# A change to a kernel

A Trainium2 kernel in raw Bass. Each change is traced through the code before it is run; then its result is given, and at the end why.

## The inputs

From the reference program:

~~~python
kernel_name = 'mk_xattn_ffn_d1_seqx_r8_220e33'
~~~

The reference program's inputs, by name, type and shape:

~~~text
x: float32 [8, 256, 256]
ctx_2048: float32 [8, 64, 256]
L0_xattn_Wq: float32 [256, 256]
L0_xattn_bq: float32 [256]
L0_xattn_Wkv: float32 [256, 512]
L0_xattn_bkv: float32 [512]
L0_xattn_Wp: float32 [256, 256]
L0_xattn_bp: float32 [256]
L0_ffn_router_w: float32 [8, 256]
L0_ffn_wg: float32 [8, 256, 256]
L0_ffn_wu: float32 [8, 256, 256]
L0_ffn_wd: float32 [8, 256, 256]
~~~

## The kernel

This version passes the check below. Parts that the changes do not touch are left out, as marked.

~~~python
import concourse.bass as bass
from concourse import mybir
from contextlib import ExitStack
import math
class Signal:
    def __init__(self, sem, per_tile):
        self.sem, self.per_tile = sem, per_tile
    def value(self, tile, nth):
        register, offset = tile
        fixed = self.per_tile * offset + nth
        return fixed if register is None else register * self.per_tile + fixed
def cross_attention_moe(nc, x, ctx_t, wq, wkv, wp, biases, router, w_experts, out):
    fp32, bf16, fp16 = mybir.dt.float32, mybir.dt.bfloat16, mybir.dt.float16
    u8, i16 = mybir.dt.uint8, mybir.dt.int16
    ALU = mybir.AluOpType
    ACT = mybir.ActivationFunctionType
    AX = mybir.AxisListType
    P = 128
    TOKENS, D = x.shape
    KEYS = ctx_t.shape[1]
    EXPERTS = router.shape[2]
    HEADS = 16
    HD = D // HEADS
    DC = D // P
    KC = KEYS // P
    TILES = TOKENS // P
    PAIRS = HEADS // 2
    PARTS = 3
    BIAS_ROWS = 65
    SLOT = 64
    ROWS = PARTS * HD
    RING = 4
    LAG = 2
    ABS_SPLIT = 5
    ABS_COUNTS = (2, 2, 2, 1, 1, 1)
    WP_AT = 6
    W_FROM, W_EACH = 6, 2
    LEVELS = 255.0
    OFFSET = 1024.0
    LN_EPS = 1e-5
    Q_EPS = 1e-5
    S_EPS = 1e-8
# ... lines 43 to 45 left out
    with ctx:
        def sb(name, shape, dt):
            return ctx.enter_context(nc.sbuf_tensor(name, shape, dt))
        def pb(name, shape, dt):
            return ctx.enter_context(nc.psum_tensor(name, shape, dt))
        def sem(name):
            return ctx.enter_context(nc.semaphore(name))
        def signal(name, per_tile=1):
            return Signal(sem(name), per_tile)
# ... lines 55 to 72 left out
        w_inv = sb("w_inv", [P, 3, EXPERTS], fp32)
# ... lines 74 to 88 left out
        V = sb("V", [P, KC, D], fp16)
# ... lines 90 to 133 left out
        lnT2 = sb("lnT2", [P, DC, P], fp32)
        a_max = sb("a_max", [P, 1], fp32)
        a_step = sb("a_step", [P, 1], fp32)
        a_inv = sb("a_inv", [P, 1], fp32)
        a_q = sb("a_q", [P, D], i16)
        aT = sb("aT", [P, DC, P], i16)
        l_max = sb("l_max", [P, 1], fp32)
        l_rank = sb("l_rank", [P, EXPERTS], fp32)
        l_top = sb("l_top", [P, 1], fp32)
        mask = sb("mask", [P, EXPERTS], bf16)
        sel_t = sb("sel_t", [P, 2, EXPERTS], fp32)
        sel = sb("sel", [P, 2, 2], fp32)
        c1 = sb("c1", [P, 1], fp32)
        c2 = sb("c2", [P, 1], fp32)
        h_scale = sb("h_scale", [P, 2, 1], fp32)
        maskT = sb("maskT", [P, 2, EXPERTS, P], bf16)
        am = sb("am", [P, DC, EXPERTS, P], bf16)
        g_relu = sb("g_relu", [P, D], fp32)
        g_square = sb("g_square", [P, D], fp32)
        h = sb("h", [P, D], fp32)
        h_max = sb("h_max", [P, 1], fp32)
        h_abs = sb("h_abs", [P, 1], fp32)
        h_inv = sb("h_inv", [P, 1], fp32)
        h_mul = sb("h_mul", [P, 1], fp32)
        y_scale = sb("y_scale", [P, 2, 1], fp32)
        h_q = sb("h_q", [P, D], i16)
        h_last = sb("h_last", [P, D], bf16)
        hT = sb("hT", [P, DC, P], i16)
        hm = sb("hm", [P, DC, EXPERTS, P], bf16)
        y = sb("y", [P, 2, D], fp32)
        y_part = sb("y_part", [P, D], fp32)
# ... lines 165 to 202 left out
        reached = {e: sem(f"reached_{e}") for e in ("sp", "pool", "dve")}
# ... lines 204 to 256 left out
        aT_done = signal("aT_done", 16)
        maskT_psum = signal("maskT_psum")
        maskT_done = signal("maskT_done")
# ... lines 260 to 268 left out
        hT_done = signal("hT_done", 16)
        last_hT_psum = sem("last_hT_psum")
        hm_done = signal("hm_done", DC)
# ... lines 272 to 274 left out
        KV, QP = slice(0, 2 * D), slice(2 * D, 4 * D)
        key_banks = [a[:, :].bitcast(bf16).rearrange("p (n q) -> p n q", q=P) for a in (back, ffn, heads_out, back)]
        def shift(tile, by):
            return tile[0], tile[1] + by
        def number(tile):
            return tile[1] if tile[0] is None else None
        def exists(tile):
            return tile[0] is not None or 0 <= tile[1] < TILES
        def unit(tile, pair):
            return shift(tile, pair // PAIRS), pair % PAIRS
        def after(eng, what, tile, nth=None):
            if not exists(tile):
                return
            eng.wait_ge(what.sem, what.value(tile, what.per_tile if nth is None else nth))
        def tile_slot(tile, slots):
            return tile[1] % slots
        def parity(tile):
            return tile[1] % 2
        LOOP_FROM, LOOP_TO, LOOP_BY = 4, TILES - 4, 4
        def run(eng, body):
            for t in range(LOOP_FROM):
                body((None, t))
            with eng.Fori(0, (LOOP_TO - LOOP_FROM) // LOOP_BY) as turn:
                for i in range(LOOP_BY):
                    body((turn * LOOP_BY, LOOP_FROM + i))
            for t in range(LOOP_TO, TILES):
                body((None, t))
        block = ctx.enter_context(nc.Block())
        def carry(eng, name):
            eng.sem_inc(reached[name], 1)
        FOURTH_LAST, THIRD_LAST, NEXT_LAST, LAST = ((None, TILES - 4), (None, TILES - 3), (None, TILES - 2),
                                                    (None, TILES - 1))
        def gate_bank(t):
            if number(t) in (TILES - 2, TILES - 1):
                return scores[0][:, parity(t), :]
            return ffn[:, :]
        def mask_bank(t):
            return front_b if number(t) in (TILES - 2, TILES - 1) else back_b
        def x2_slot(t):
            return tile_slot(t, 4)
        def arrived(eng, sems, t):
            p = parity(t)
            fixed = 8 * (t[1] - p) + 16
            eng.wait_ge(sems[p], fixed if t[0] is None else t[0] * 8 + fixed)
        def by_head(a):
            return a.rearrange("p (h d) -> p h d", d=HD)
        @block.sync
        def _(sp):
            def rows(v, t):
                return v[t[1]] if t[0] is None else v[t[0] + t[1]]
            def load(into, done, t):
                sp.dma_start(into[:, parity(t), :], rows(x_v, t)).then_inc(done[parity(t)], 16)
            sp.dma_start(bias_row[:, :], biases.broadcast_to([BIAS_ROWS, 4 * D])).then_inc(got_bias, 16)
            load(x_ln, x_ln_in, (None, 0))
            sp.dma_start(wkv_sb[:, :, :], wkv.rearrange("(c p) n -> p c n", p=P)).then_inc(got_kv, 16)
            load(x_ln, x_ln_in, (None, 1))
            sp.dma_start(wp_raw[:, :, :], wp.rearrange("(c p) n -> p c n", p=P)).then_inc(got_wp, 16)
            sp.dma_start(rT[:, :, :], router.rearrange("c p e -> p c e")).then_inc(got_router, 16)
            load(x_res, x_res_in, (None, 0))
            load(x_res, x_res_in, (None, 1))
            after(sp, ln1_done, (None, 0))
            load(x_ln, x_ln_in, (None, 2))
            for c in range(DC):
                sp.wait_ge(v_int_ready, c + 1)
                sp.dma_start_transpose(V[:, :, c * P:(c + 1) * P], v_i[:, c, :]).then_inc(V_ready, 16)
            def sp_after(what, tile, nth=None):
                if exists(tile):
                    after(sp, what, tile, nth)
                    carry(sp, "sp")
            def turn_probs(t, pair):
                sp_after(exp_done, t, 2 * pair + 2)
                before, b_pair = unit(t, pair - RING)
                sp_after(pv_done, before, b_pair + 1)
                sp.dma_start_transpose(probsT[:, pair % RING, :, :],
                                       probs[:, pair % RING, :, :].rearrange("p a k -> p (a k)")) \
                    .then_inc(probsT_done[pair % RING].sem, 16)
            def store(t):
                sp_after(y_done, t)
                sp.dma_start(rows(out_v, t), y[:, parity(t), :]).then_inc(y_out[parity(t)], 16)
            def turn_input(t):
                sp_after(a_q_done, t)
                sp_after(am_done, shift(t, -1))
                sp.dma_start_transpose(aT[:, :, :], a_q[:, :]).then_inc(aT_done.sem, 16)
            def turn_hidden(t):
                sp_after(h_q_done, t)
                sp_after(hm_done, shift(t, -1))
                sp.dma_start_transpose(hT[:, :, :], h_q[:, :]).then_inc(hT_done.sem, 16)
            def tile_work(t):
                ahead, ahead2, ahead3 = shift(t, 1), shift(t, 2), shift(t, 3)
                back1, ffn1, ffn2, ffn3 = shift(t, -1), shift(t, -2), shift(t, -3), shift(t, -4)
                for u in range(PAIRS):
                    if exists(t):
                        turn_probs(t, u)
                    if u == 1 and exists(ffn2):
                        turn_hidden(ffn2)
                    if u == 4 and exists(ffn3):
                        store(ffn3)
                    if u == 4 and exists(ahead3):
                        sp_after(ln1_done, ahead)
                        load(x_ln, x_ln_in, ahead3)
                    if u == 6 and exists(ahead) and number(t) != 0:
                        sp_after(x2_done, back1)
                        load(x_res, x_res_in, ahead)
                    if u == 7 and exists(back1):
                        turn_input(back1)
            run(sp, tile_work)
            turn_hidden(THIRD_LAST)
            store(FOURTH_LAST)
# ... lines 383 to 387 left out
            for i in range(2):
                sp.wait_ge(y_out[i], 16 * (TILES // 2 + 1))
        def raw(n):
            return w_raw[:, :, n // 3, n % 3, :]
        def made(n):
            m, e = n % 3, n // 3
            return gu_w[:, :, e, m, :] if m < 2 else dn_w[:, :, e, :]
        def rounded_weights(n):
            return made(n).bitcast(i16)
        @block.scalar
        def _(act):
# ... lines 399 to 406 left out
            def weights_abs(e):
                act.wait_ge(got_experts[e], 16)
                for m in range(3):
                    if 3 * e + m:
                        act.wait_ge(w_abs_ready, 3 * e + m)
                    nc.scalar.activation(w_scratch[:, :, :], raw(3 * e + m), ACT.Abs,
                                         accum_out=w_abs[:, m, e:e + 1]).then_inc(w_abs_ready, 1)
            def from_psum(psum_ready, done, t, to, bank, func=ACT.Copy):
                after(act, psum_ready, t)
                nc.scalar.activation(to, bank, func).then_inc(done.sem, 1)
            def chunks(bank):
                return bank[:, 0:D].rearrange("p (c q) -> p c q", q=P)
            def first_norm_out(t):
                from_psum(lnT1_psum, lnT1_done, t, lnT1[:, :, :], chunks(front))
            def queries_out(t):
                after(act, scores_done, shift(t, -2))
                from_psum(qT_psum, qT_done, t, qT[:, parity(t), :, :], front_b)
            def attention_out(t):
                from_psum(attnT_psum, attnT_done, t, attnT[:, :, :], chunks(back))
            def second_norm_out(t):
                from_psum(lnT2_psum, lnT2_done, t, lnT2[:, :, :], chunks(back))
            def residual_out(t):
                after(act, y_done, shift(t, -4))
                from_psum(proj_psum, x2_done, t, x2[:, x2_slot(t), :], back[:, 0:D])
            def result_out(t):
                after(act, y_psum, t)
                after(act, y_scale_done, t)
                after(act, y_done, shift(t, -1))
                nc.scalar.activation(y_part[:, :], ffn[:, 0:D], ACT.Copy, scale=y_scale[:, parity(t), :]) \
                    .then_inc(y_part_done.sem, 1)
            def mask_out(t):
                after(act, hm_done, shift(t, -2))
                from_psum(maskT_psum, maskT_done, t, maskT[:, parity(t), :, :], mask_bank(t))
            def gate_out(t):
                from_psum(gu_psum, relu_done, t, g_relu[:, :], gate_bank(t)[:, 0:D], ACT.Relu)
                after(act, relu_done, t)
                after(act, h_done, shift(t, -1))
                nc.scalar.activation(g_square[:, :], g_relu[:, :], ACT.Square).then_inc(square_done.sem, 1)
            def exps(t, pair):
                t, pair = unit(t, pair)
                if not exists(t):
                    return
                after(act, nb_done, t, pair + 1)
                before, b_pair = unit(t, pair - RING)
                after(act, probsT_done[b_pair % RING], before, 16 * (b_pair // RING + 1))
                if pair == 0:
                    after(act, rz_done, shift(t, -2))
                i, s = pair % 2, pair % RING
                low = probs[:, s, :, :].rearrange("p a b -> p (a b)").bitcast(u8) \
                    .rearrange("p (a b two) -> p a b two", a=2, two=2)
                for j in range(2):
                    hd = 2 * pair + j
                    nc.scalar.activation(low[:, j, :, 0], scores[i][:, j, :], ACT.Exp,
                                         bias=nb[:, i, j:j + 1], scale=q_scale[:, parity(t), hd:hd + 1],
                                         accum_out=z[:, parity(t), hd:hd + 1]).then_inc(exp_done.sem, 1)
            def weights_ternary(n):
                for i in range(n + 1, n + W_EACH, 2):
                    act.wait_ge(w_scaled, i + 1)
                    nc.scalar.activation(made(i), rounded_weights(i), ACT.Sign).then_inc(w_ready_act, 1)
            first_norm_out((None, 0))
            act.wait_ge(qp_bias_cleared, 1)
# ... lines 468 to 483 left out
                if k == 1:
                    weights_abs(3)
            queries_out((None, 0))
            for e in range(4, ABS_SPLIT):
                weights_abs(e)
            act.wait_ge(probs_set, RING // 2)
            exps((None, 0), 0)
            first_norm_out((None, 1))
            def tile_work(t):
                ahead, ahead2, ahead3 = shift(t, 1), shift(t, 2), shift(t, 3)
                back1, ffn1, ffn2, ffn3 = shift(t, -1), shift(t, -2), shift(t, -3), shift(t, -4)
                for u in range(PAIRS):
                    exps(t, u + 1)
                    if t[0] is None and 0 <= 8 * t[1] + u - W_FROM - 1 < 3 * EXPERTS // W_EACH:
                        weights_ternary(W_EACH * (8 * t[1] + u - W_FROM - 1))
                    if u == 1:
                        if exists(ffn1):
                            mask_out(ffn1)
                    if u == 2:
                        if exists(back1):
                            attention_out(back1)
                        if exists(ffn3):
                            result_out(ffn3)
                    if u == 3:
                        if exists(back1):
                            residual_out(back1)
                    if u == 4:
                        if exists(ahead):
                            queries_out(ahead)
                    if u == 5:
                        if exists(ahead2):
                            first_norm_out(ahead2)
                    if u == 6:
                        if exists(ffn1):
                            gate_out(ffn1)
                        if exists(back1):
                            second_norm_out(back1)
# ... lines 521 to 530 left out
            result_out(NEXT_LAST)
            after(act, hm_done, NEXT_LAST)
            act.wait_ge(last_hT_psum, 1)
            nc.scalar.activation(hT[:, :, :], front_b[:, 0:DC, :], ACT.Copy).then_inc(hT_done.sem, 16)
            result_out(LAST)
        @block.gpsimd
        def _(pool):
            for i in range(RING // 2):
                nc.gpsimd.memset(probs[:, 2 * i:2 * i + 2, :, :], OFFSET).then_inc(probs_set, 1)
            pool.wait_ge(zero_ready, 1)
            nc.gpsimd.affine_select(out=ident[:, :], in_=ident[:, :], compare_op=ALU.not_equal, fill=1.0,
                                    base=0, pattern=[[-1, P]], channel_multiplier=1).then_inc(idents_ready, 1)
            nc.gpsimd.memset(bias3[:, QP].bitcast(fp32), 0.0).then_inc(qp_bias_cleared, 1)
            nc.gpsimd.memset(ones_b[:, :], 1.0).then_inc(ones_ready, 1)
            nc.gpsimd.memset(k_rep[:, :, :, ROWS:SLOT].rearrange("p k h s -> p (k h) s"), 0.0).then_inc(ones_ready, 1)
            nc.gpsimd.memset(q_rep[:, :, PARTS, :], 0.0).then_inc(q_rep_set, 1)
            def rstd(t, mv, mv_done, var, v_done, r, done):
                after(pool, mv_done, t)
                nc.gpsimd.tensor_tensor(var[:, :], mv[:, 1:2], eps[:, :], ALU.add).then_inc(v_done.sem, 1)
                after(pool, v_done, t)
                nc.gpsimd.tensor_tensor(r[:, :], var[:, :], minus_half[:, :], ALU.pow).then_inc(done.sem, 1)
            def rounded(t, x, x_ready, nth, inverse, q, q_read, q_done):
                after(pool, x_ready, t, nth)
                after(pool, q_read, shift(t, -1))
                carry(pool, "pool")
                nc.gpsimd.tensor_scalar(q[:, :], x[:, :], inverse[:, :], 1.0, ALU.mult, ALU.mult).then_inc(q_done.sem, 1)
            def first_rstd(t):
                rstd(t, mv1, mv1_done, var1, var1_done, rstd1, rstd1_done)
            def second_rstd(t):
                rstd(t, mv2, mv2_done, var2, var2_done, rstd2, rstd2_done)
# ... lines 561 to 576 left out
            def q_scales(t):
                after(pool, q_chain, t, 2)
                after(pool, exp_done, shift(t, -2))
                for i, scaled in enumerate((q_nscale, q_scale)):
                    nc.gpsimd.tensor_tensor(scaled[:, parity(t), :], q_step[:, :], head_scale[:, i, :],
                                            ALU.mult).then_inc(q_scale_done.sem, 1)
# ... lines 583 to 588 left out
            pool.wait_ge(qp_bias_rest, 1)
            nc.gpsimd.tensor_tensor(bias_row[:, QP], bias_r1[:, QP], bias_mid[:, QP], ALU.subtract) \
                .then_inc(qp_bias_rest, 1)
            for i in range(2):
                nc.gpsimd.memset(y[:, i, :], 0.0).then_inc(y_out[i], 16)
            q_scales((None, 0))
            bias((None, 0), 0)
            bias((None, 0), 1)
            def value_sums():
                pool.wait_ge(V_ready, 16 * DC)
                nc.gpsimd.tensor_tensor(V_half[:, :, :], V[:, 0:KC // 2, :], V[:, KC // 2:KC, :], ALU.add) \
                    .then_inc(V_half_ready, 1)
                pool.wait_ge(V_half_ready, 1)
                nc.gpsimd.tensor_tensor(V_sum[:, :], V_half[:, 0, :], V_half[:, 1, :], ALU.add) \
                    .then_inc(V_sum_ready, 1)
            def input_rounded(t):
                rounded(t, ln2, a_chain, 3, a_inv, a_q, aT_done, a_q_done)
            def input_square(t):
                after(pool, a_chain, t, 2)
                nc.gpsimd.tensor_tensor(c1[:, :], a_step[:, :], a_step[:, :], ALU.mult).then_inc(c_chain.sem, 1)
            def hidden_scale(t):
                after(pool, sel_done, t)
                nc.gpsimd.tensor_tensor(c2[:, :], a_step[:, :], sel[:, parity(t), 0:1], ALU.mult) \
                    .then_inc(c_chain.sem, 1)
                after(pool, c_chain, t)
                nc.gpsimd.tensor_tensor(h_scale[:, parity(t), :], c1[:, :], c2[:, :], ALU.mult) \
                    .then_inc(h_scale_done.sem, 1)
            def hidden_rounded(t):
                rounded(t, h, h_chain, 4, h_mul, h_q, hT_done, h_q_done)
            def result_scale(t):
                after(pool, y_part_done, shift(t, -2))
                nc.gpsimd.tensor_tensor(y_scale[:, parity(t), :], h_abs[:, :], sel[:, parity(t), 1:2], ALU.mult) \
                    .then_inc(y_scale_done.sem, 1)
            def result(t):
                after(pool, y_part_done, t)
                after(pool, x2_done, t)
                arrived(pool, y_out, t)
                nc.gpsimd.tensor_tensor(y[:, parity(t), :], y_part[:, :], x2[:, x2_slot(t), :], ALU.add) \
                    .then_inc(y_done.sem, 1)
            def weights_scaled(n):
                m, e = n % 3, n // 3
                pool.wait_ge(w_step_ready, 2)
                nc.gpsimd.tensor_scalar(rounded_weights(n), raw(n), w_inv[:, m, e:e + 1], 1.0, ALU.mult, ALU.min) \
                    .then_inc(w_scaled, 1)
            def tile_work(t):
                ahead, ahead2, ahead3 = shift(t, 1), shift(t, 2), shift(t, 3)
                back1, ffn1, ffn2, ffn3 = shift(t, -1), shift(t, -2), shift(t, -3), shift(t, -4)
                for u in range(PAIRS):
                    bias(t, u + 2)
                    if t[0] is None and 0 <= 8 * t[1] + u - W_FROM < 3 * EXPERTS // W_EACH:
                        for n in range(W_EACH):
                            weights_scaled(W_EACH * (8 * t[1] + u - W_FROM) + n)
                    if number(t) == 0 and u == 0:
                        value_sums()
                    if u == 0:
                        if exists(ffn2):
                            hidden_rounded(ffn2)
                    if u == 1:
                        if exists(ffn2):
                            result_scale(ffn2)
                        if exists(ahead2):
                            first_rstd(ahead2)
                    if u == 2:
                        if exists(ahead):
                            q_scales(ahead)
                    if u == 3:
                        if exists(ffn3):
                            result(ffn3)
                    if u == 4:
                        if exists(ffn1):
                            hidden_scale(ffn1)
                        if exists(back1):
                            second_rstd(back1)
                    if u == 6:
                        if exists(back1):
                            input_rounded(back1)
                    if u == 7:
                        if exists(back1):
                            input_square(back1)
# ... lines 668 to 680 left out
            after(pool, h_q_done, LAST)
            nc.gpsimd.tensor_copy(h_last[:, :], h_q[:, :]).then_inc(h_last_done, 1)
            result_scale(LAST)
            result(NEXT_LAST)
            result(LAST)
        @block.vector
        def _(dve):
# ... lines 688 to 708 left out
            nc.vector.tensor_copy(bias3[64:65, KV], bias_row[64:65, KV]).then_inc(kv_bias_ready, 1)
            def first_stats(t):
                arrived(dve, x_ln_in, t)
                nc.vector.bn_stats(bn1[:, :], x_ln[:, parity(t), :]).then_inc(bn1_done.sem, 1)
            def first_aggregate(t):
                after(dve, bn1_done, t)
                carry(dve, "dve")
                nc.vector.bn_aggr(mv1[:, :], bn1[:, :]).then_inc(mv1_done.sem, 1)
            def first_norm(t):
                after(dve, rstd1_done, t)
                after(dve, lnT1_psum, shift(t, -1))
                nc.vector.tensor_scalar(ln1[:, :], x_ln[:, parity(t), :], mv1[:, 0:1], rstd1[:, :],
                                        ALU.subtract, ALU.mult).then_inc(ln1_done.sem, 1)
            def query_steps(t):
                after(dve, q_psum, t)
                nc.vector.tensor_reduce(q_max[:, :], by_head(front[:, 0:D]), axis=AX.X,
                                        op=ALU.max, apply_absolute_value=True).then_inc(q_chain.sem, 1)
                after(dve, q_chain, t, 1)
                after(dve, q_scale_done, shift(t, -1))
                nc.vector.tensor_scalar(q_step[:, :], q_max[:, :], 1.0 / 127.0, S_EPS * math.sqrt(HD),
                                        ALU.mult, ALU.max).then_inc(q_chain.sem, 1)
            def query_inverse(t):
                after(dve, q_chain, t, 2)
                nc.vector.reciprocal(q_inv[:, :], q_step[:, :]).then_inc(q_chain.sem, 1)
            def query_scaled(t):
                after(dve, q_chain, t, 3)
                nc.vector.tensor_tensor(by_head(q_s[:, :]), by_head(front[:, 0:D]),
                                        q_inv[:, :].unsqueeze(2).broadcast_to([P, HEADS, HD]),
                                        ALU.mult).then_inc(q_chain.sem, 1)
            def query_rounded(t):
                after(dve, q_chain, t, 4)
                after(dve, qT_psum, shift(t, -1))
                nc.vector.tensor_copy(q_rep[:, :, 0:PARTS, :],
                                      by_head(q_s[:, :]).unsqueeze(2).broadcast_to([P, HEADS, PARTS, HD])) \
                    .then_inc(q_rep_done.sem, 1)
            def maxima(t, pair):
                t, pair = unit(t, pair)
                if not exists(t):
                    return
                after(dve, scores_done, t, pair + 1)
                nc.vector.tensor_reduce(s_max[:, pair % 2, :], scores[pair % 2][:, :, :], axis=AX.X, op=ALU.max) \
                    .then_inc(max_done.sem, 1)
# ... lines 751 to 761 left out
            def half(i):
                return slice(i * KC // 2, (i + 1) * KC // 2)
            def heads_of(a, i):
                return a[:, half(i), :].rearrange("p k (h d) -> p (k h) d", d=HD)
            def flat(a, i):
                return a[:, half(i), :].rearrange("p k h -> p (k h)")
            def spread(a, i):
                return flat(a, i).unsqueeze(2).broadcast_to([P, KC // 2 * HEADS, HD])
            def part(j, i):
                return k_rep[:, half(i), :, j * HD:(j + 1) * HD].rearrange("p k h d -> p (k h) d")
            def key_max(i):
                dve.wait_ge(k_psum, (i + 1) * KC // 2)
                nc.vector.tensor_reduce(flat(k_max, i), heads_of(k_psum_v, i), axis=AX.X, op=ALU.max,
                                        apply_absolute_value=True).then_inc(k_chain[i], 1)
            def key_step(i):
                dve.wait_ge(k_chain[i], 1)
                nc.vector.tensor_scalar(flat(k_step, i), flat(k_max, i), 1.0 / 127.0, S_EPS, ALU.mult, ALU.max) \
                    .then_inc(k_chain[i], 1)
            def key_inverse(i):
                dve.wait_ge(k_chain[i], 2)
                nc.vector.reciprocal(flat(k_inv, i), flat(k_step, i)).then_inc(k_chain[i], 1)
            def key_rounded(i):
                dve.wait_ge(k_chain[i], 3)
                nc.vector.tensor_tensor(heads_of(k_i, i), heads_of(k_psum_v, i), spread(k_inv, i), ALU.mult) \
                    .then_inc(k_chain[i], 1)
            def key_value(i):
                dve.wait_ge(k_chain[i], 4)
                nc.vector.tensor_tensor(heads_of(k_q, i), heads_of(k_i, i), spread(k_step, i), ALU.mult) \
                    .then_inc(k_chain[i], 1)
            def key_part_0(i):
                dve.wait_ge(k_chain[i], 5)
                nc.vector.tensor_copy(part(0, i), heads_of(k_q, i)).then_inc(k_chain[i], 1)
            def key_rest_0(i):
                dve.wait_ge(k_chain[i], 6)
                nc.vector.tensor_tensor(heads_of(k_r1, i), heads_of(k_q, i), part(0, i), ALU.subtract) \
                    .then_inc(k_chain[i], 1)
            def key_part_1(i):
                dve.wait_ge(k_chain[i], 7)
                nc.vector.tensor_copy(part(1, i), heads_of(k_r1, i)).then_inc(k_chain[i], 1)
            def key_rest_1(i):
                dve.wait_ge(k_chain[i], 8)
                nc.vector.tensor_tensor(heads_of(k_s, i), heads_of(k_r1, i), part(1, i), ALU.subtract) \
                    .then_inc(k_chain[i], 1)
            def key_part_2(i):
                dve.wait_ge(k_chain[i], 9)
                if i == 0:
                    dve.wait_ge(ones_ready, 2)
                nc.vector.tensor_copy(part(2, i), heads_of(k_s, i)).then_inc(k_rep_ready, 1)
# ... lines 810 to 834 left out
            for c in range(DC):
                dve.wait_ge(v_psum, c + 1)
                nc.vector.tensor_reduce(v_max[:, c:c + 1], scores[1][:, c, :], axis=AX.X, op=ALU.max,
                                        apply_absolute_value=True).then_inc(v_chain, 1)
            dve.wait_ge(v_chain, DC)
            nc.vector.tensor_scalar(v_step[:, :], v_max[:, :], 1.0 / 127.0, S_EPS, ALU.mult, ALU.max) \
                .then_inc(v_chain, 1)
            dve.wait_ge(v_chain, DC + 1)
# ... lines 843 to 852 left out
            def output_rows():
                dve.wait_ge(got_wp, 16)
                for c in range(DC):
                    nc.vector.tensor_scalar(wp_sb[:, c, :], wp_raw[:, c, :], v_step[:, c:c + 1], 0.0,
                                            ALU.mult, ALU.add).then_inc(wp_ready, 1)
            def weights_abs(n):
                m, e = n % 3, n // 3
                dve.wait_ge(got_experts[e], 16)
                nc.vector.tensor_reduce(w_abs[:, m, e:e + 1], raw(n), axis=AX.XY, op=ALU.add,
                                        apply_absolute_value=True).then_inc(w_abs_ready_dve, 1)
            for n in range(3 * ABS_SPLIT, 3 * ABS_SPLIT + ABS_COUNTS[0]):
                weights_abs(n)
            def weight_steps():
                dve.wait_ge(w_sum_psum, 1)
                nc.vector.tensor_scalar(w_step[:, :, :].rearrange("p m e -> p (m e)"), ffn[:, 0:3 * EXPERTS],
                                        1.0 / (D * D), Q_EPS, ALU.mult, ALU.max).then_inc(w_step_ready, 1)
                dve.wait_ge(w_step_ready, 1)
                nc.vector.reciprocal(w_inv[:, :, :], w_step[:, :, :]).then_inc(w_step_ready, 1)
                nc.vector.tensor_tensor(tab_t[:, :], w_step[:, 0, :], w_step[:, 0, :], ALU.mult).then_inc(w_chain, 1)
                nc.vector.tensor_scalar(tab[:, 1, :], w_step[:, 2, :], 1.0 / 127.0, 0.0, ALU.mult, ALU.add) \
                    .then_inc(w_chain, 1)
                dve.wait_ge(w_chain, 2)
                nc.vector.tensor_tensor(tab[:, 0, :], tab_t[:, :], w_step[:, 1, :], ALU.mult).then_inc(w_chain, 1)
            def weights_ternary(n):
                for i in range(n, n + W_EACH, 2):
                    dve.wait_ge(w_scaled, i + 1)
                    nc.vector.tensor_scalar(made(i), rounded_weights(i), -1.0, 1.0, ALU.max, ALU.mult) \
                        .then_inc(w_ready, 1)
            def sums_inverse(t):
                after(dve, exp_done, t)
                after(dve, attn_done, shift(t, -1))
                nc.vector.reciprocal(rz[:, :], z[:, parity(t), :]).then_inc(rz_done.sem, 1)
            def heads_normalised(t):
                after(dve, rz_done, t)
                after(dve, pv_done, t)
                after(dve, attnT_psum, shift(t, -1))
                nc.vector.tensor_tensor(by_head(attn[:, :]), by_head(heads_out[:, 0:D]),
                                        rz[:, :].unsqueeze(2).broadcast_to([P, HEADS, HD]), ALU.mult) \
                    .then_inc(attn_done.sem, 1)
            def second_stats(t):
                after(dve, x2_done, t)
                nc.vector.bn_stats(bn2[:, :], x2[:, x2_slot(t), :]).then_inc(bn2_done.sem, 1)
            def second_aggregate(t):
                after(dve, bn2_done, t)
                carry(dve, "dve")
                nc.vector.bn_aggr(mv2[:, :], bn2[:, :]).then_inc(mv2_done.sem, 1)
            def second_norm(t):
                after(dve, rstd2_done, t)
                after(dve, lnT2_psum, shift(t, -1))
                nc.vector.tensor_scalar(ln2[:, :], x2[:, x2_slot(t), :], mv2[:, 0:1], rstd2[:, :],
                                        ALU.subtract, ALU.mult).then_inc(ln2_done.sem, 1)
            def input_max(t):
                after(dve, ln2_done, t)
                nc.vector.tensor_reduce(a_max[:, :], ln2[:, :], axis=AX.X, op=ALU.max,
                                        apply_absolute_value=True).then_inc(a_chain.sem, 1)
            def input_step(t):
                after(dve, a_chain, t, 1)
                after(dve, h_scale_done, shift(t, -1))
                nc.vector.tensor_scalar(a_step[:, :], a_max[:, :], 1.0 / 127.0, Q_EPS / 127.0,
                                        ALU.mult, ALU.max).then_inc(a_chain.sem, 1)
            def input_inverse(t):
                after(dve, a_chain, t, 2)
                nc.vector.reciprocal(a_inv[:, :], a_step[:, :]).then_inc(a_chain.sem, 1)
            def logit_max(t):
                after(dve, logits_psum, t)
                nc.vector.tensor_reduce(l_max[:, :], back[:, 0:EXPERTS], axis=AX.X, op=ALU.max) \
                    .then_inc(l_chain.sem, 1)
            def logit_rank(t):
                after(dve, l_chain, t, 1)
                nc.vector.scalar_tensor_tensor(out=l_rank[:, :], in0=back[:, 0:EXPERTS], scalar=l_max[:, :],
                                               in1=order[:, :], op0=ALU.is_equal, op1=ALU.mult) \
                    .then_inc(l_chain.sem, 1)
            def logit_top(t):
                after(dve, l_chain, t, 2)
                nc.vector.tensor_reduce(l_top[:, :], l_rank[:, :], axis=AX.X, op=ALU.max).then_inc(l_chain.sem, 1)
            def expert_mask(t):
                after(dve, l_chain, t, 3)
                after(dve, maskT_psum, shift(t, -1))
                nc.vector.tensor_scalar(mask[:, :], l_rank[:, :], l_top[:, :], 1.0, ALU.is_equal, ALU.mult) \
                    .then_inc(mask_done.sem, 1)
            def expert_steps(t):
                after(dve, mask_done, t)
                nc.vector.tensor_tensor(sel_t[:, :, :], mask[:, :].unsqueeze(1).broadcast_to([P, 2, EXPERTS]),
                                        tab[:, :, :], ALU.mult).then_inc(sel_chain.sem, 1)
            def expert_select(t):
                after(dve, sel_chain, t)
                nc.vector.tensor_reduce(sel[:, parity(t), :], sel_t[:, :, :], axis=AX.X, op=ALU.add) \
                    .then_inc(sel_done.sem, 1)
            def by_expert(t, c, to, src, src_done, done, free):
                if c == 0:
                    after(dve, maskT_done, t)
                    after(dve, src_done, t)
                    after(dve, free, shift(t, -1))
                nc.vector.tensor_tensor(to[:, c, :, :], maskT[:, parity(t), :, :],
                                        src[:, c, :].unsqueeze(1).broadcast_to([P, EXPERTS, P]),
                                        ALU.mult).then_inc(done.sem, 1)
            def hidden(t):
                after(dve, square_done, t)
                after(dve, h_q_done, shift(t, -1))
                nc.vector.tensor_tensor(h[:, :], g_square[:, :], gate_bank(t)[:, D:2 * D], ALU.mult) \
                    .then_inc(h_done.sem, 1)
            def hidden_max(t):
                after(dve, h_done, t)
                nc.vector.tensor_reduce(h_max[:, :], h[:, :], axis=AX.X, op=ALU.max, apply_absolute_value=True) \
                    .then_inc(h_chain.sem, 1)
            def hidden_abs(t):
                after(dve, h_chain, t, 1)
                after(dve, h_scale_done, t)
                after(dve, y_scale_done, shift(t, -1))
                nc.vector.tensor_scalar(h_abs[:, :], h_max[:, :], h_scale[:, parity(t), :], Q_EPS,
                                        ALU.mult, ALU.max).then_inc(h_chain.sem, 1)
            def hidden_inverse(t):
                after(dve, h_chain, t, 2)
                nc.vector.reciprocal(h_inv[:, :], h_abs[:, :]).then_inc(h_chain.sem, 1)
            def hidden_factor(t):
                after(dve, h_chain, t, 3)
                nc.vector.tensor_scalar(h_mul[:, :], h_inv[:, :], h_scale[:, parity(t), :], 127.0,
                                        ALU.mult, ALU.mult).then_inc(h_chain.sem, 1)
            def tile_work(t):
                ahead, ahead2, ahead3 = shift(t, 1), shift(t, 2), shift(t, 3)
                back1, ffn1, ffn2, ffn3 = shift(t, -1), shift(t, -2), shift(t, -3), shift(t, -4)
                for u in range(PAIRS):
                    maxima(t, u + 2)
                    if number(t) == 0 and u + 1 < len(ABS_COUNTS):
                        first = 3 * ABS_SPLIT + sum(ABS_COUNTS[:u + 1])
                        for n in range(first, first + ABS_COUNTS[u + 1]):
                            weights_abs(n)
                    if u == 0:
                        if exists(ffn2):
                            hidden_inverse(ffn2)
                        if exists(ffn1):
                            expert_steps(ffn1)
                        if exists(ffn2):
                            hidden_factor(ffn2)
                        if exists(ffn1):
                            expert_select(ffn1)
                        if exists(ffn3):
                            by_expert(ffn3, 1, hm, hT, hT_done, hm_done, y_psum)
                        if exists(ahead2):
                            first_stats(ahead2)
                    if u == 1:
                        if exists(back1):
                            sums_inverse(back1)
                        if exists(ahead2):
                            first_aggregate(ahead2)
                        if exists(back1):
                            heads_normalised(back1)
                        if exists(ahead):
                            query_steps(ahead)
                            query_inverse(ahead)
                    if u == 2:
                        if exists(ahead):
                            query_scaled(ahead)
                        if exists(ffn1):
                            by_expert(ffn1, 0, am, aT, aT_done, am_done, gu_psum)
                    if u == 3:
                        if exists(ahead):
                            query_rounded(ahead)
                        if exists(ffn1):
                            by_expert(ffn1, 1, am, aT, aT_done, am_done, gu_psum)
                    if u == 4:
                        if exists(ahead2):
                            first_norm(ahead2)
                        if exists(back1):
                            second_stats(back1)
                            second_aggregate(back1)
                    if u == 5:
                        if exists(ffn2):
                            by_expert(ffn2, 0, hm, hT, hT_done, hm_done, y_psum)
                        if exists(back1):
                            second_norm(back1)
                    if u == 6:
                        if exists(back1):
                            input_max(back1)
                            input_step(back1)
                            input_inverse(back1)
                    if u == 7:
                        if exists(back1):
                            logit_max(back1)
                        if exists(ffn1):
                            hidden(ffn1)
                        if exists(back1):
                            logit_rank(back1)
                        if exists(ffn1):
                            hidden_max(ffn1)
                        if exists(back1):
# ... lines 1039 to 1051 left out
            hidden_factor(THIRD_LAST)
            by_expert(FOURTH_LAST, 1, hm, hT, hT_done, hm_done, y_psum)
            heads_normalised(LAST)
            expert_steps(NEXT_LAST)
            expert_select(NEXT_LAST)
            by_expert(NEXT_LAST, 0, am, aT, aT_done, am_done, gu_psum)
            second_stats(LAST)
            second_aggregate(LAST)
            by_expert(NEXT_LAST, 1, am, aT, aT_done, am_done, gu_psum)
            second_norm(LAST)
            input_max(LAST)
            input_step(LAST)
            input_inverse(LAST)
            for c in range(DC):
                by_expert(THIRD_LAST, c, hm, hT, hT_done, hm_done, y_psum)
            logit_max(LAST)
            logit_rank(LAST)
# ... lines 1069 to 1089 left out
        def _(pe):
            def add_bias(to, which):
                nc.tensor.matmul(to, ones_b[:, 0:P], bias3[:, which * D:(which + 1) * D], start=True, stop=False)
            def product(to, lhs, rhs, biased=False):
                for c in range(DC):
                    last = nc.tensor.matmul(to, lhs(c), rhs(c), start=(c == 0 and not biased), stop=(c == DC - 1))
                return last
            def turn_norm(t, bank, ln, done, psum):
                after(pe, done, t)
                for c in range(DC):
                    last = nc.tensor.transpose(bank[:, c * P:(c + 1) * P], ln[:, c * P:(c + 1) * P], ident[:, :])
                last.then_inc(psum.sem, 1)
            def queries(t, c):
                if c == 0:
                    after(pe, lnT1_done, t)
                    add_bias(front[:, 0:D], 2)
                ins = nc.tensor.matmul(front[:, 0:D], lnT1[:, c, :], wq_sb[:, c, :], start=False, stop=(c == DC - 1))
                if c == DC - 1:
                    ins.then_inc(q_psum.sem, 1)
# ... lines 1109 to 1117 left out
            def score(t, pair):
                t, pair = unit(t, pair)
                if not exists(t):
                    return
                if pair == 0:
                    after(pe, qT_done, t)
                before, b_pair = unit(t, pair - 2)
                for j in range(2):
                    after(pe, exp_done, before, 2 * b_pair + j + 1)
                    r = slice(j * SLOT, j * SLOT + ROWS)
                    last = nc.tensor.matmul(scores[pair % 2][:, j, :], qT[r, parity(t), pair, :],
                                            kT[r, pair, :], start=True, stop=True)
                last.then_inc(scores_done.sem, 1)
# ... lines 1131 to 1185 left out
            FFN_PARTS = 4
# ... lines 1187 to 1203 left out
            def projection(t):
                after(pe, attnT_done, t)
                if number(t) == 0:
                    pe.wait_ge(wp_ready, DC)
                add_bias(back[:, 0:D], 3)
                for c in range(DC):
                    nc.tensor.matmul(back[:, 0:D], attnT[:, c, :], wp_sb[:, c, :], start=False, stop=False)
                arrived(pe, x_res_in, t)
                nc.tensor.matmul(back[:, 0:D], ident[:, :], x_res[:, parity(t), :], start=False, stop=True) \
                    .then_inc(proj_psum.sem, 1)
            def route(t):
                if number(t) == 0:
                    pe.wait_ge(got_router, 16)
                after(pe, lnT2_done, t)
                product(back[:, 0:EXPERTS], lambda c: lnT2[:, c, :], lambda c: rT[:, c, :]) \
                    .then_inc(logits_psum.sem, 1)
            def spread_mask(t):
                after(pe, mask_done, t)
                for e in range(EXPERTS):
                    last = nc.tensor.transpose(mask_bank(t)[:, e, :], mask[:, e:e + 1].broadcast_to([P, P]),
                                               ident_b[:, :])
                last.then_inc(maskT_psum.sem, 1)
            def down(t, part):
                if part == 0:
                    if number(t) in (TILES - 3, TILES - 2, TILES - 1):
                        after(pe, y_part_done, shift(t, -1))
                    else:
                        after(pe, h_done, shift(t, 1))
                each = DC * EXPERTS // FFN_PARTS
                if part * each % EXPERTS == 0:
                    after(pe, hm_done, t, part * each // EXPERTS + 1)
                for i in range(part * each, (part + 1) * each):
                    c, e = i // EXPERTS, i % EXPERTS
                    last = nc.tensor.matmul(ffn[:, 0:D], hm[:, c, e, :], dn_w[:, c, e, :],
                                            start=(i == 0), stop=(i == DC * EXPERTS - 1))
                if part == FFN_PARTS - 1:
                    last.then_inc(y_psum.sem, 1)
            def turn_attention(t):
                if number(t) != TILES - 1:
                    after(pe, maskT_done, shift(t, -1))
                turn_norm(t, back, attn, attn_done, attnT_psum)
            def turn_first_norm(t):
                after(pe, qT_done, shift(t, -1))
                turn_norm(t, front, ln1, ln1_done, lnT1_psum)
            def turn_second_norm(t):
                turn_norm(t, back, ln2, ln2_done, lnT2_psum)
            def tile_work(t):
                ahead, ahead2, ahead3 = shift(t, 1), shift(t, 2), shift(t, 3)
                back1, ffn1, ffn2, ffn3 = shift(t, -1), shift(t, -2), shift(t, -3), shift(t, -4)
                for u in range(PAIRS):
                    score(t, u + 2)
                    if u == 2:
                        if exists(back1):
                            turn_attention(back1)
                    if u == 6:
                        if exists(ffn1):
                            gate_up(ffn1, 3)
                    values(t, u - LAG)
                    if u == 0:
                        if exists(ffn1):
                            spread_mask(ffn1)
                        if exists(ahead):
                            if number(t) == 0:
                                queries(ahead, 0)
                            queries(ahead, 1)
                        if exists(ffn3):
                            down(ffn3, 0)
                    if u == 1:
                        if exists(ffn3):
                            down(ffn3, 1)
                            down(ffn3, 2)
                            down(ffn3, 3)
                    if u == 3:
                        if exists(back1):
                            projection(back1)
                        if exists(ffn1):
                            gate_up(ffn1, 0)
                    if u == 4:
                        if exists(ahead):
                            turn_queries(ahead)
                        if exists(ffn1):
                            gate_up(ffn1, 1)
                    if u == 5:
                        if exists(ffn1):
                            gate_up(ffn1, 2)
                        if exists(ahead2):
                            turn_first_norm(ahead2)
                    if u == 6:
                        if exists(back1):
                            turn_second_norm(back1)
                    if u == 7:
                        if exists(back1):
                            route(back1)
                        if exists(ahead2):
                            queries(ahead2, 0)
                    if number(t) == 0 and u == W_FROM - 1:
                        pe.wait_ge(w_abs_ready, 3 * ABS_SPLIT)
                        pe.wait_ge(w_abs_ready_dve, 3 * (EXPERTS - ABS_SPLIT))
                        nc.tensor.matmul(ffn[:, 0:3 * EXPERTS], ones[:, :],
                                         w_abs[:, :, :].rearrange("p m e -> p (m e)"),
                                         start=True, stop=True).then_inc(w_sum_psum, 1)
# ... lines 1305 to 1309 left out
            spread_mask(NEXT_LAST)
            down(FOURTH_LAST, 0)
            down(FOURTH_LAST, 1)
            projection(LAST)
            down(FOURTH_LAST, 2)
            down(FOURTH_LAST, 3)
            gate_up(NEXT_LAST, 0)
            gate_up(NEXT_LAST, 1)
# ... lines 1318 to 1334 left out
def kernel(**inputs):
# ... lines 1336 to 1342 left out
    def by_chunk(w):
        return w.transpose(2, 0, 1).reshape(chunks, 128, experts, -1)
# ... lines 1345 to 1356 left out
    for name, v in laid.items():
        v = np.ascontiguousarray(v)
        arrays[f"in_{name}"] = v
        args.append(nc.dram_tensor(f"in_{name}", v.shape, mybir.dt.from_np(v.dtype), kind="ExternalInput").ap())
    out = nc.dram_tensor("out_x", (batch * tokens, dim), mybir.dt.float32, kind="ExternalOutput").ap()
# ... lines 1362 to 1365 left out
~~~

## The check

Each version is built for the chip and then run in the instruction-level simulator with its race detector on. The run must end, and the outputs must be finite and agree with the reference within bounds. A version can fail by a data race, a semaphore race, a deadlock, NaN or inf, wrong values, a read of memory that it has not written, or a refusal by the build. The simulator fills memory that was never written with NaN and refuses most reads of bytes that still belong to an earlier tile.

## Change 1, to the kernel above

~~~diff
--- before.py
+++ after.py
@@ -354,11 +354,11 @@
             def turn_input(t):
                 sp_after(a_q_done, t)
                 sp_after(am_done, shift(t, -1))
-                sp.dma_start_transpose(aT[:, :, :], a_q[:, :]).then_inc(aT_done.sem, 16)
+                sp.dma_start_transpose(aT[:, :, :].bitcast(bf16), a_q[:, :].bitcast(bf16)).then_inc(aT_done.sem, 16)
             def turn_hidden(t):
                 sp_after(h_q_done, t)
                 sp_after(hm_done, shift(t, -1))
-                sp.dma_start_transpose(hT[:, :, :], h_q[:, :]).then_inc(hT_done.sem, 16)
+                sp.dma_start_transpose(hT[:, :, :].bitcast(bf16), h_q[:, :].bitcast(bf16)).then_inc(hT_done.sem, 16)
             def tile_work(t):
                 ahead, ahead2, ahead3 = shift(t, 1), shift(t, 2), shift(t, 3)
                 back1, ffn1, ffn2, ffn3 = shift(t, -1), shift(t, -2), shift(t, -3), shift(t, -4)
~~~

### Trace

1. The diff has two hunks' worth of lines in one block.
 - `turn_input`: source `a_q` ([P, D], i16) and destination `aT` ([P, DC, P], i16) are both viewed as bf16. The semaphore `aT_done` keeps its increment of 16.
 - `turn_hidden`: `h_q` ([P, D], i16) and `hT` ([P, DC, P], i16) get the same views. `hT_done` keeps its 16.
 - No buffer, wait, slot or index moves.

2. Do shape and size survive the bitcast? i16 and bf16 are both 2 bytes, so `a_q[:, :]` stays [128, D] and `aT[:, :, :]` stays [128, DC, 128], with the same start and steps. `bitcast` on whole and sliced access patterns is already used in `made(n).bitcast(i16)`, `bias3[:, QP].bitcast(fp32)` and `a[:, :].bitcast(bf16)`. No space changes.

3. Is a bf16 DMA transpose legal on this queue? The Trainium skill's DMA page asks for HWDGE, an SBUF destination, a 2-byte dtype (it names bf16 and fp16), a partition dimension that is a multiple of 16, and no cast. The issuing engine is SP, the destinations are in SBUF, there are 128 partitions, and source and destination dtypes match after the change. The operands meet those conditions, so a build refusal does not follow.

4. Ordering, first trip. `turn_input((None, 0))` runs in the SP pass of tile 1 at u == 7. `sp_after(a_q_done, t)` waits for 1, and `am_done` of tile -1 does not exist. The increment takes `aT_done` to 16. On Vector, `by_expert(ffn1, 0, am, aT, aT_done, ...)` in the pass of tile 2 waits for 16.
 Middle trip, tile 5: `a_q_done` >= 6, then `am_done` of tile 4, then `aT_done` reaches 96.
 Overwriting `a_q` is held by `after(pool, q_read, shift(t, -1))` with `q_read` = `aT_done`.
 End: `turn_hidden(THIRD_LAST)` is printed. The LAST `hT` comes from the Activation queue, `nc.scalar.activation(hT[:, :, :], front_b[:, 0:DC, :], ACT.Copy)`, and is not touched.
 All DMA transposes visible here are issued from SP, one stream. Nothing about races or deadlock moves.

5. What bit patterns do the transposes now carry as bf16? `rounded` writes `q` with `tensor_scalar(q, x, inverse, 1.0, ALU.mult, ALU.mult)` into an i16 tile. For `a_q`, x is `ln2` and the inverse is 1 / max(a_max/127, Q_EPS/127). The stored integers therefore lie in about -127..127. `ln2` is a mean-subtracted normalisation, so each nonconstant row has negative entries.
 Integer -1 is 0xFFFF. As bf16 that has sign 1, exponent 0xFF and mantissa 0x7F: a NaN. Integer -127 is 0xFF81: exponent 0xFF, mantissa 1, also a NaN. Every integer from -1 to -127 is a bf16 NaN. Positive integers 1..127 are 0x0001..0x007F, subnormals, and are finite.

6. Does the same hold for `h_q`? `h` is `g_square * gate_bank(t)[:, D:2 * D]`. The square is nonnegative, but the second factor is a plain product and takes both signs. Its scale maps the row maximum to about 127, so negative integers appear there as well.

7. Could the NaN view be harmless? The readers, `by_expert` with `src[:, c, :]`, still take `aT` and `hT` as i16. A transpose that moves raw bytes would give back the same integers, and the final output would be right. On the chip the transpose is described as a reordering on the write side, which suggests raw bytes.
 The check, however, counts NaN "on the way" as a failure, and the simulator marks unwritten memory with NaN. An operand declared bf16 that holds 0xFFFF is a NaN operand under its declared dtype. Under i16 no pattern can be NaN. The Trainium skill does not say whether a simulated transfer inspects floating operands, so some chance of passing remains.

8. Other transposes for comparison. `probs` starts at `OFFSET` = 1024.0 with only low bytes overwritten, which stays a finite pattern in fp16. LAST's hidden values are converted numerically by `tensor_copy(h_last, h_q)` into real bf16 before the turn, so they are ordinary finite numbers. The two changed calls are the ones visible that present raw signed integers as floats.

9. Weighing: shapes, legality, waits and slots are unchanged. The one new fact is that the first `turn_input` on tile 0 reads `a_q` as bf16 with about half its elements NaN, certain on every schedule. `turn_hidden` follows with the same fault. The forecast is that NaN is reported on the way at the first `aT` transpose; the remaining doubt is a purely bytewise transfer, which would pass.

Verdict before the run: it produces NaN or inf (chance of passing: 30 in 100).

### Result

The version produced NaN or inf.

~~~text
NonfiniteError: a_q has 16254 nan elements, 49.603271484375%
~~~

## Trying a fix

Step 5 found it: under the bf16 view, every negative integer in `a_q` is a NaN. The 16254 elements are 49.603% of its 128 x 256 = 32768. Step 6 finds the same in `h_q`. Both views need a 2-byte type without NaN patterns.

~~~diff
--- before.py
+++ after.py
@@ -355,9 +355,9 @@
                 sp_after(a_q_done, t)
                 sp_after(am_done, shift(t, -1))
-                sp.dma_start_transpose(aT[:, :, :].bitcast(bf16), a_q[:, :].bitcast(bf16)).then_inc(aT_done.sem, 16)
+                sp.dma_start_transpose(aT[:, :, :].bitcast(mybir.dt.uint16), a_q[:, :].bitcast(mybir.dt.uint16)).then_inc(aT_done.sem, 16)
             def turn_hidden(t):
                 sp_after(h_q_done, t)
                 sp_after(hm_done, shift(t, -1))
-                sp.dma_start_transpose(hT[:, :, :].bitcast(bf16), h_q[:, :].bitcast(bf16)).then_inc(hT_done.sem, 16)
+                sp.dma_start_transpose(hT[:, :, :].bitcast(mybir.dt.uint16), h_q[:, :].bitcast(mybir.dt.uint16)).then_inc(hT_done.sem, 16)
             def tile_work(t):
                 ahead, ahead2, ahead3 = shift(t, 1), shift(t, 2), shift(t, 3)
~~~

The reinterpreted views stay on both ends of both transposes, but uint16 has no NaN pattern, so 0xFFFF travels as an ordinary word and the i16 readers see -1 again. Shapes, waits and increments stay as they were. The new risk is a build that refuses uint16 in the transpose; the passing kernel already transposes the other 2-byte integer type, i16, so that risk is small. Chance of passing: 91 in 100.

The patched version passed the check.

The run confirms that the uint16 views pass the check; the patched version was not run on a chip. The patch only quiets the check, since the same 16-bit words move and `by_expert` still reads them as i16. It gives up the bf16 view, which is the part of the change that the check objects to. The `hT` line was not tested alone, so it is not proven to be needed.

## Why change 1 failed

The deciding rule is read from the message together with the diff: the simulator checks a transfer's source for NaN under the dtype of the view that the call passes, not under the tile's own. Before the change that view was i16, in which no pattern is NaN. The Trainium skill's DMA page describes the crossbar transpose as a reordering of 2-byte data, and the readers keep i16, so a chip would likely be unharmed (not run).

The trace in hindsight. The forecast was right, and by the true cause. Step 5 decided it. Step 7 quotes the check as counting NaN "on the way", words that the printed check does not contain: it asks for finite outputs and lists NaN or inf as a failure. Step 8 leaned on unprinted lines: the declaration of `probs` is left out, so its fp16 reading is a guess. Step 7 left open whether a simulated transfer inspects its float operand; the result settles that it does, on the source `a_q`. The `hT` call named in step 6 had the same bf16 view; the patched version gives it uint16 as well, and no run reported it.

To carry over. When a change re-views integer data as a float dtype for a copy or DMA transpose, work out which stored integers are NaN patterns in that dtype: this simulator rejects them at the source operand even though the bytes are only moved.
